# A change to a kernel

A Trainium2 kernel in Tile for eight cores. Each change is traced through the code before it is run; then its result is given, and at the end why.

## The inputs

From the reference program:

~~~python
kernel_name = 'mk_audio_tower_d1_tok_audfeat1024_r4_910d22'
~~~

The reference program's inputs, by name, type and shape, before any split over the cores:

~~~text
x: bfloat16 [32, 250, 256]
L0_tok_ln_gamma: bfloat16 [512]
L0_tok_ln_beta: bfloat16 [512]
L0_tok_W: bfloat16 [256, 512]
L0_tok_b: bfloat16 [256]
L0_attn_W_q: bfloat16 [256, 256]
L0_attn_W_k: bfloat16 [256, 256]
L0_attn_W_v: bfloat16 [256, 256]
L0_attn_b_q: bfloat16 [256]
L0_attn_b_k: bfloat16 [256]
L0_attn_b_v: bfloat16 [256]
L0_ffn_shared_up: bfloat16 [1024, 256]
L0_ffn_shared_gate: bfloat16 [1024, 256]
L0_ffn_shared_down: bfloat16 [256, 1024]
L0_ffn_routed_up: bfloat16 [7, 1024, 256]
L0_ffn_routed_gate: bfloat16 [7, 1024, 256]
L0_ffn_routed_down: bfloat16 [7, 256, 1024]
L0_ffn_router_w: bfloat16 [7, 256]
~~~

## The kernel

This version passes the check below.

~~~python
from concourse import bass, mybir
from concourse.dve_ops import TENSOR_TENSOR_REDUCE
from concourse.libnrt import PhysicalAddress, get_dma_mask_from_physical, logical_to_physical_core_id
from concourse.masks import make_identity
F32 = mybir.dt.float32
BF = mybir.dt.bfloat16
F16 = mybir.dt.float16
I32 = mybir.dt.int32
ACT = mybir.ActivationFunctionType
ALU = mybir.AluOpType
AX = mybir.AxisListType
CORES = ("core_a", "core_b", "hbm")
NB, T, D, FI, E, DFF = 4, 125, 256, 512, 7, 1024
TOK = NB * T
SL = 2 * TOK
GROUP = [list(range(8))]
GROUPS = [[7], [0, 1], [2, 3, 4], [5, 6]]
def input_shard_spec():
    return {
        "x": (CORES, None, None),
        "L0_ffn_shared_gate": (CORES, None),
        "L0_ffn_shared_up": (CORES, None),
        "L0_ffn_shared_down": (None, CORES),
        "L0_ffn_routed_gate": (None, CORES, None),
        "L0_ffn_routed_up": (None, CORES, None),
        "L0_ffn_routed_down": (None, None, CORES),
    }
def two(ap):
    return ap.rearrange("p (j t) -> p j t", j=2)
def kernel(tc, ins, outs):
    nc = tc.nc
    with (
        tc.sbuf_pool(name="const", bufs=1) as cp,
        tc.sbuf_pool(name="work", bufs=2) as wp,
        tc.psum_pool(name="psum", bufs=1) as pp,
    ):
        k = Kernel(tc, nc, ins, outs[0], cp, wp, pp)
        with tc.manual_schedule(engines={nc.tensor.engine, nc.scalar.engine, nc.vector.engine, nc.gpsimd.engine}):
            with tc.sbuf_pool(name="early", bufs=1) as ep:
                k.front(ep)
            with tc.sbuf_pool(name="late", bufs=1, reuse_waits="tile") as lp:
                k.ffn(lp)
class Kernel:
    def __init__(self, tc, nc, ins, out, cp, wp, pp):
        self.tc, self.nc, self.ins, self.out = tc, nc, ins, out
        self.cp, self.wp, self.pp = cp, wp, pp
    def bank(self, shape, dt, tag="g"):
        return self.pp.tile(shape, dt, name=tag, tag=tag, bufs=4 if tag == "g" else 2)
    def front(self, ep):
        nc, ins, cp, wp, tc = self.nc, self.ins, self.cp, self.wp, self.tc
        zero = ep.tile([128, 512], BF, name="zero")
        nc.vector.memset(zero[:], 0.0)
        xt = ep.tile([T, NB, FI], BF, name="xt")
        wtok = ep.tile([128, 2, FI], BF, name="wtok")
        xin = [ins["x"][b].rearrange("(t r) c -> t (r c)", r=2) for b in range(NB)]
        nc.scalar.preload_act_table_set("natural_log_exp_and_others")
        nc.scalar.dma_start(out=xt[:, 1, :], in_=xin[1])
        nc.scalar.dma_start(out=wtok[:], in_=ins["L0_tok_W"].rearrange("(k p) f -> p k f", p=128))
        for b in (0, 2, 3):
            nc.sync.dma_start(out=xt[:, b, :], in_=xin[b])
        gb = cp.tile([8, 128], BF, name="gb")
        rows = cp.tile([16, 128], BF, name="rows")
        nc.gpsimd.dma_start(out=gb[0:4, :], in_=ins["L0_tok_ln_gamma"].rearrange("(c p) -> c p", p=128))
        nc.gpsimd.dma_start(out=gb[4:8, :], in_=ins["L0_tok_ln_beta"].rearrange("(c p) -> c p", p=128))
        ident = self.ident = cp.tile([128, 128], BF, name="ident")
        make_identity(nc, ident[:])
        eps = cp.tile([128, 1], F32, name="eps")
        nc.gpsimd.memset(eps[:], 1e-5)
        ones = cp.tile([1, 128], BF, name="ones")
        nc.gpsimd.memset(ones[:], 1.0)
        btok = cp.tile([1, D], BF, name="btok")
        nc.gpsimd.dma_start(out=btok[:], in_=ins["L0_tok_b"].rearrange("(o d) -> o d", o=1))
        nc.gpsimd.dma_start(out=rows[0:2, :], in_=ins["L0_attn_b_q"].rearrange("(c p) -> c p", p=128))
        nc.gpsimd.dma_start(out=rows[2:16, :], in_=ins["L0_ffn_router_w"].rearrange("e (c p) -> (e c) p", p=128))
        bv = cp.tile([T, D], BF, name="bv")
        nc.gpsimd.dma_start(out=bv[:], in_=ins["L0_attn_b_v"].rearrange("(o d) -> o d", o=1).broadcast_to([T, D]))
        wq = ep.tile([128, 2, D], BF, name="wq")
        wk = ep.tile([128, 2, D], BF, name="wk")
        wv = ep.tile([128, 2, D], BF, name="wv")
        gn = ep.tile([128, 8, D], BF, name="gn")
        un = ep.tile([128, 8, D], BF, name="un")
        dn = ep.tile([128, 2, 8, 128], BF, name="dn")
        nc.sync.dma_start(out=gn[:, 7, :], in_=ins["L0_ffn_shared_gate"][:, :])
        nc.sync.dma_start(out=un[:, 7, :], in_=ins["L0_ffn_shared_up"][:, :])
        nc.sync.dma_start(out=dn[:, :, 7, :], in_=ins["L0_ffn_shared_down"].rearrange("(k p) f -> p k f", p=128))
        nc.sync.dma_start(out=wq[:], in_=ins["L0_attn_W_q"].rearrange("(k p) f -> p k f", p=128))
        nc.sync.dma_start(out=wk[:], in_=ins["L0_attn_W_k"].rearrange("(k p) f -> p k f", p=128))
        nc.sync.dma_start(out=wv[:], in_=ins["L0_attn_W_v"].rearrange("(k p) f -> p k f", p=128))
        for a, b in ((0, 2), (2, 7)):
            nc.sync.dma_start(out=gn[:, a:b, :], in_=ins["L0_ffn_routed_gate"][a:b].rearrange("e p h -> p e h"))
            nc.sync.dma_start(out=un[:, a:b, :], in_=ins["L0_ffn_routed_up"][a:b].rearrange("e p h -> p e h"))
            for k in range(2):
                nc.sync.dma_start(out=dn[:, k, a:b, :], in_=ins["L0_ffn_routed_down"][a:b, k * 128:(k + 1) * 128, :].rearrange("e p f -> p e f"))
        mine = self.mine = [ep.tile([128, len(g), 768], BF, name=f"mine{i}") for i, g in enumerate(GROUPS)]
        full = self.full = [cp.tile([128, 8, len(g), 768], BF, name=f"full{i}") for i, g in enumerate(GROUPS)]
        self.w = {e: full[i][:, :, j, :] for i, g in enumerate(GROUPS) for j, e in enumerate(g)}
        self.nw = 0
        def warm(n, tag=None):
            junk = self.bank([128, 512], F32) if tag else self.pp.tile([128, 512], F32, name="junk", tag=f"acc{self.nw % 2}")
            self.nw += not tag
            for _ in range(n):
                nc.tensor.matmul(junk[:], zero[:, 0:128], zero[:], start=True, stop=True)
        halves = []
        def wtrans(e, tag=None):
            i, j = next((i, g.index(e)) for i, g in enumerate(GROUPS) if e in g)
            if tag:
                p = self.bank([128, 768], BF, tag)
            else:
                p = self.pp.tile([128, 768], BF, name="wt", tag=f"acc{self.nw % 2}")
                self.nw += 1
            for k in range(2):
                nc.tensor.transpose(p[:, k * 128:(k + 1) * 128], gn[:, e, k * 128:(k + 1) * 128], ident[:])
            for k in range(2):
                nc.tensor.transpose(p[:, 256 + k * 128:256 + (k + 1) * 128], un[:, e, k * 128:(k + 1) * 128], ident[:])
            for k in range(2):
                nc.tensor.transpose(p[:, 512 + k * 128:512 + (k + 1) * 128], dn[:, k, e, :], ident[:])
            for h in range(2):
                halves.append(lambda copy, h=h: copy(mine[i][:, j, h * 384:(h + 1) * 384], p[:, h * 384:(h + 1) * 384]))
        def evac(n=1, copy=nc.scalar.copy):
            for _ in range(n):
                halves.pop(0)(copy)
        def stats(src, mv, j, name):
            st = wp.tile([T, 6], F32, name=name + "st")
            nc.vector.bn_stats(st[:], src)
            return lambda: nc.vector.bn_aggr(mv[:, j, :], st[:])
        def rsqrt(mv, name):
            n = mv.shape[1]
            r = wp.tile([T, n], F32, name=f"{name}rs{n}")
            nc.scalar.activation(r[:], mv[:, :, 1], ACT.Ln, bias=eps[0:T, :])
            nc.scalar.activation(r[:], r[:], ACT.Exp, scale=-0.5)
            return r
        def normalise(dst, src, mv, r, j):
            nc.vector.tensor_scalar(dst, src, mv[:, j, 0:1], r[:, j:j + 1], ALU.subtract, ALU.mult)
        h1 = self.h2 = cp.tile([T, NB, D], F32, name="h1")
        hnT = ep.tile([128, 2, TOK], BF, name="hnT")
        xn = [ep.tile([T, 2, FI], BF, name=f"xn{g}") for g in range(2)]
        hn = [x[:, :, 0:D] for x in xn]
        xnT = [ep.tile([128, 4, 2, T], BF, name=f"xnT{g}") for g in range(2)]
        mv1 = [wp.tile([T, 2, 2], F32, name=f"mv1{g}") for g in range(2)]
        mv2 = [wp.tile([T, 2, 2], F32, name=f"mv2{g}") for g in range(2)]
        mv3 = [wp.tile([T, 2, 2], F32, name=f"mv3{g}") for g in range(2)]
        wtT = ep.tile([128, 4, D], BF, name="wtT")
        wtg = ep.tile([128, 4, D], BF, name="wtg")
        colf = cp.tile([128, 4], F32, name="colf")
        colb = cp.tile([128, 4], BF, name="colb")
        brow = cp.tile([1, D], BF, name="brow")
        S = [slice(2 * g * T, (2 * g + 2) * T) for g in range(2)]
        B2 = [slice(2 * g, 2 * g + 2) for g in range(2)]
        def x_transpose(g, j):
            p = self.bank([128, 4, T + 1], BF)
            for c in range(4):
                nc.tensor.transpose(p[:, c, 0:T], xn[g][:, j, c * 128:(c + 1) * 128], ident[0:T, 0:T])
            return lambda: (nc.scalar.copy if j else nc.vector.tensor_copy)(xnT[g][:, :, j, :], p[:, :, 0:T])
        def project(g, j):
            q = self.bank([T, D], F32)
            for c in range(4):
                nc.tensor.matmul(q[:], xnT[g][:, c, j, :], wtg[:, c, :], start=(c == 0), stop=False)
            def finish():
                nc.tensor.matmul(q[:], ones[:, 0:T], brow[:], start=False, stop=True)
                nc.scalar.activation(h1[:, 2 * g + j, :], q[:], ACT.Relu)
            return finish
        def hn_transpose(g):
            p = self.bank([128, 2, 2, T + 1], BF)
            for c in range(2):
                for j in range(2):
                    nc.tensor.transpose(p[:, c, j, 0:T], hn[g][:, j, c * 128:(c + 1) * 128], ident[0:T, 0:T])
            nc.vector.tensor_copy(hnT[:, :, S[g]].rearrange("p c (j t) -> p c j t", j=2), p[:, :, :, 0:T])
        qT = ep.tile([128, 2, TOK], BF, name="qT")
        kT = ep.tile([128, 2, TOK], BF, name="kT")
        bqs = cp.tile([128, 2], BF, name="bqs")
        rwt = cp.tile([128, 14], BF, name="rwt")
        self.rw = rwt[:].rearrange("p (e c) -> p c e", c=2)
        vt = ep.tile([T, NB, D], BF, name="vt")
        pe = ep.tile([T, NB, T], BF, name="pe")
        peT = ep.tile([T, NB, T], BF, name="peT")
        nmax = cp.tile([T, NB], F32, name="nmax")
        rinv = cp.tile([T, NB], F32, name="rinv")
        onec = cp.tile([128, 1], BF, name="onec")
        nc.gpsimd.memset(onec[:], 1.0)
        hn3 = self.hn3 = cp.tile([T, NB, D], F16, name="hn3")
        hn3T = self.hn3T = cp.tile([128, 2, TOK], BF, name="hn3T")
        ident16 = self.ident16 = cp.tile([128, 128], F16, name="ident16")
        nc.gpsimd.tensor_copy(ident16[:], ident[:])
        def qk(g):
            pk = self.bank([128, 2, 2 * T], F32)
            pq = self.bank([128, 2, 2 * T], F32)
            for p, w in ((pk, wk), (pq, wq)):
                for m in range(2):
                    for k in range(2):
                        nc.tensor.matmul(p[:, m, :], w[:, k, m * 128:(m + 1) * 128], hnT[:, k, S[g]], start=(k == 0), stop=(k == 1))
            nc.scalar.copy(kT[:, :, S[g]], pk[:])
            if g:
                return lambda: nc.vector.tensor_scalar(qT[:, :, S[g]], pq[:], 0.0625, None, ALU.mult)
            return lambda: nc.scalar.activation(qT[:, :, S[g]], pq[:], ACT.Copy, scale=0.0625)
        def values(g):
            p = self.bank([T, 2, D], F32, "m")
            for j in range(2):
                b = 2 * g + j
                for k in range(2):
                    nc.tensor.matmul(p[:, j, :], hnT[:, k, b * T:(b + 1) * T], wv[:, k, :], start=(k == 0), stop=(k == 1))
            return lambda: nc.scalar.copy(vt[:, B2[g], :], p[:])
        def scores(g):
            sp = self.bank([T, 2, T], F32)
            for j in range(2):
                b = 2 * g + j
                kb = slice(b * T, (b + 1) * T)
                for k in range(2):
                    nc.tensor.matmul(sp[:, j, :], bqs[:, k:k + 1].broadcast_to([128, T]), kT[:, k, kb], start=(k == 0), stop=False)
                for k in range(2):
                    nc.tensor.matmul(sp[:, j, :], qT[:, k, kb], kT[:, k, kb], start=False, stop=(k == 1))
            return sp
        def rowmax(g, sp):
            nc.vector.tensor_reduce(nmax[:, B2[g]], sp[:], axis=AX.X, op=ALU.max, negate=True)
            for j in range(2):
                b = 2 * g + j
                nc.scalar.activation(pe[:, b, :], sp[:, j, :], ACT.Exp, bias=nmax[:, b:b + 1])
        def probs(g):
            p = self.bank([T, 2, T + 1], BF)
            for j in range(2):
                nc.tensor.transpose(p[:, j, 0:T], pe[:, 2 * g + j, :], ident[0:T, 0:T])
            nc.vector.tensor_copy(peT[:, B2[g], :], p[:, :, 0:T])
        def attend(g):
            z = self.bank([T, 2], F32, "m")
            p = self.bank([T, 2, D], F32)
            for j in range(2):
                nc.tensor.matmul(z[:, j:j + 1], peT[:, 2 * g + j, :], onec[0:T, :], start=True, stop=True)
            for j in range(2):
                b = 2 * g + j
                nc.tensor.matmul(p[:, j, :], peT[:, b, :], vt[:, b, :], start=True, stop=True)
            def add(j):
                b = 2 * g + j
                nc.vector.scalar_tensor_tensor(h1[:, b, :], p[:, j, :], rinv[:, b:b + 1], h1[:, b, :], ALU.mult, ALU.add)
            return lambda: nc.vector.reciprocal(rinv[:, B2[g]], z[:]), add
        def stats3(g):
            fs = [stats(h1[:, 2 * g + j, :], mv3[g], j, "c") for j in range(2)]
            for f in fs:
                f()
            return rsqrt(mv3[g], "c")
        def ln3(g, r):
            for j in range(2):
                b = 2 * g + j
                normalise(hn3[:, b, :], h1[:, b, :], mv3[g], r, j)
        def hn3_transpose(g):
            p = self.bank([128, 2, 2, T + 1], F16)
            for j in range(2):
                for c in range(2):
                    nc.tensor.transpose(p[:, c, j, 0:T], hn3[:, 2 * g + j, c * 128:(c + 1) * 128], ident16[0:T, 0:T])
            nc.vector.tensor_copy(hn3T[:, :, S[g]].rearrange("p c (j t) -> p c j t", j=2), p[:, :, :, 0:T])
        gather = tc.collective(replica_groups=GROUP, shared_outs=[f[:] for f in full], sems=len(GROUPS))
        cc = gather.__enter__()
        def send(i):
            cc.remote_dma_broadcast_einops(full[i][:], mine[i][:], remote_sem=cc.sems[i], repeat="R p e f -> S p R e f")
        warm(7)
        rp = self.bank([128, 8], BF, "m")
        nc.tensor.transpose(rp[:], gb[:], ident[0:8, 0:8])
        warm(1)
        def norm1(b, r):
            normalise(xn[b // 2][:, b % 2, :], xt[:, b, :], mv1[b // 2], r, b % 2)
        def stats1(b):
            return stats(xt[:, b, :], mv1[b // 2], b % 2, "a")
        def stats2(b):
            return stats(h1[:, b, :], mv2[b // 2], b % 2, "b")
        def scaled(c):
            nc.scalar.activation(wtg[:, c, :], pw[c // 2][:, c % 2, :], ACT.Copy, scale=colf[:, c:c + 1])
        a0 = stats1(0)
        a1 = stats1(1)
        a0()
        a1()
        r = rsqrt(mv1[0], "a")
        nc.vector.tensor_copy(colf[:], rp[:, 0:4])
        a0 = stats1(2)
        pw = []
        for h in range(2):
            p = self.pp.tile([128, 2, D], BF, name="pw", tag=f"acc{self.nw % 2}")
            self.nw += 1
            for c in range(2):
                for k in range(2):
                    nc.tensor.transpose(p[:, c, k * 128:(k + 1) * 128], wtok[:, k, (2 * h + c) * 128:(2 * h + c + 1) * 128], ident[:])
            pw.append(p)
        norm1(0, r)
        norm1(1, r)
        t0 = x_transpose(0, 0)
        t1 = x_transpose(0, 1)
        warm(3, "g")
        a1 = stats1(3)
        for c in range(4):
            scaled(c)
        t0()
        a0()
        a1()
        t1()
        r = rsqrt(mv1[1], "a")
        nc.vector.tensor_copy(colb[:], rp[:, 4:8])
        for h in range(2):
            nc.vector.tensor_copy(wtT[:, 2 * h:2 * h + 2, :], pw[h][:])
        q0 = project(0, 0)
        bp = self.bank([1, D], F32, "m")
        nc.tensor.matmul(bp[:], ones[:, 0:1], btok[:], start=True, stop=False)
        for c in range(4):
            nc.tensor.matmul(bp[:], colb[:, c:c + 1], wtT[:, c, :], start=False, stop=(c == 3))
        nc.scalar.copy(brow[:], bp[:])
        q1 = project(0, 1)
        norm1(2, r)
        norm1(3, r)
        t2 = x_transpose(1, 0)
        t2()
        q0()
        q1()
        t3 = x_transpose(1, 1)
        t3()
        a0 = stats2(0)
        a1 = stats2(1)
        a0()
        a1()
        r = rsqrt(mv2[0], "b")
        q2 = project(1, 0)
        q2()
        q3 = project(1, 1)
        q3()
        wtrans(7)
        warm(1, "g")
        a2 = stats2(2)
        for j in range(2):
            normalise(hn[0][:, j, :], h1[:, j, :], mv2[0], r, j)
        rp = self.bank([128, 16], BF, "m")
        nc.tensor.transpose(rp[:], rows[:], ident[0:16, 0:16])
        a3 = stats2(3)
        hn_transpose(0)
        evac(2)
        send(0)
        a2()
        a3()
        r = rsqrt(mv2[1], "b")
        for j in range(2):
            normalise(hn[1][:, j, :], h1[:, 2 + j, :], mv2[1], r, j)
        nc.vector.tensor_scalar(bqs[:], rp[:, 0:2], 0.0625, None, ALU.mult)
        q0 = qk(0)
        q0()
        hn_transpose(1)
        v0 = values(0)
        sp0 = scores(0)
        rowmax(0, sp0)
        nc.vector.tensor_copy(rwt[:], rp[:, 2:16])
        q1 = qk(1)
        q1()
        for b in range(NB):
            nc.gpsimd.tensor_add(h1[:, b, :], h1[:, b, :], bv[:])
        probs(0)
        v0()
        v1 = values(1)
        sp1 = scores(1)
        recip, add = attend(0)
        v1()
        rowmax(1, sp1)
        self.constants()
        recip()
        add(0)
        add(1)
        wtrans(0)
        wtrans(1)
        evac(2)
        probs(1)
        b0 = stats(h1[:, 0, :], mv3[0], 0, "c")
        b1 = stats(h1[:, 1, :], mv3[0], 1, "c")
        wtrans(2)
        recip, add = attend(1)
        evac(2)
        send(1)
        recip()
        add(0)
        add(1)
        wtrans(3)
        evac(3)
        b0()
        b1()
        r0 = rsqrt(mv3[0], "c")
        b2 = stats(h1[:, 2, :], mv3[1], 0, "c")
        b3 = stats(h1[:, 3, :], mv3[1], 1, "c")
        evac(1)
        wtrans(4)
        wtrans(5, "m")
        wtrans(6, "m")
        warm(3, "g")
        b2()
        b3()
        r1 = rsqrt(mv3[1], "c")
        nb = wp.tile([T, 1], F32, name="nb")
        nc.vector.scalar_tensor_tensor(nb[:], mv3[0][:, 1, 0:1], -1.0, r0[:, 1:2], ALU.mult, ALU.mult)
        nc.scalar.activation(hn3[:, 1, :], h1[:, 1, :], ACT.Identity, scale=r0[:, 1:2], bias=nb[:])
        normalise(hn3[:, 0, :], h1[:, 0, :], mv3[0], r0, 0)
        for j in range(2):
            normalise(hn3[:, 2 + j, :], h1[:, 2 + j, :], mv3[1], r1, j)
        nc.scalar.preload_act_table_set("silu_and_others")
        hn3_transpose(0)
        hn3_transpose(1)
        evac(2)
        evac(2, nc.vector.tensor_copy)
        self.router()
        evac(2)
        send(2)
        send(3)
        for i in range(len(GROUPS)):
            cc.wait_inc(cc.sems[i], 16, acquire=[full[i][:]])
        gather.__exit__(None, None, None)
    def router(self):
        nc, cp = self.nc, self.cp
        lp = self.bank([T, NB, E], F32)
        for b in range(NB):
            for k in range(2):
                nc.tensor.matmul(lp[:, b, :], self.hn3T[:, k, b * T:(b + 1) * T], self.rw[:, k, :], start=(k == 0), stop=(k == 1))
        iot = cp.tile([T, 2, NB, E], F32, name="iot")
        nc.gpsimd.iota(iot[:], pattern=[[0, 2], [0, NB], [1, E]], base=0, channel_multiplier=0, allow_small_or_imprecise_dtypes=True)
        lg = cp.tile([T, NB, 8], F32, name="lg")
        nc.gpsimd.memset(lg[:, :, E:], -3.0e38)
        nc.vector.tensor_copy(lg[:, :, 0:E], lp[:])
        mx = cp.tile([T, NB, 8], F32, name="mx")
        ix = cp.tile([T, NB, 8], mybir.dt.uint32, name="ix")
        for b in range(NB):
            nc.vector.max(mx[:, b, :], lg[:, b, :])
        for b in range(NB):
            nc.vector.max_index(ix[:, b, :], mx[:, b, :], lg[:, b, :])
        top = ix[:, :, 0:2].rearrange("p b i -> p i b").unsqueeze(3).broadcast_to([T, 2, NB, E])
        oh = self.oh = cp.tile([T, 2, NB, E], F32, name="oh")
        lt = cp.tile([T, 2, NB, E], F32, name="lt")
        mk = self.mk = cp.tile([T, NB, E], BF, name="mk")
        cm = self.cm = cp.tile([T, NB, E], BF, name="cm")
        nc.vector.tensor_tensor(oh[:], iot[:], top, ALU.is_equal)
        nc.vector.tensor_tensor(lt[:], iot[:], top, ALU.is_gt)
        nc.vector.tensor_tensor(mk[:], oh[:, 0], oh[:, 1], ALU.add)
        nc.vector.tensor_tensor(cm[:], lt[:, 0], lt[:, 1], ALU.add)
        ld = self.ld = cp.tile([T, NB, E], F32, name="ld")
        nc.vector.tensor_tensor(ld[:], lg[:, :, 0:E], mx[:, :, 0:1].broadcast_to([T, NB, E]), ALU.subtract)
        self.th = cp.tile([T, NB, E], F32, name="th")
    def slots_pe(self):
        nc = self.nc
        mk, cm = self.mk, self.cm
        sl = self.sl = self.bank([T, NB, E], F32, "m")
        nc.tensor.matmul(sl[:], self.upper[0:T, 0:T], mk[:], start=True, stop=False)
        for b in range(3):
            nc.tensor.matmul(sl[:, b + 1:, :], self.allone[0:T, 0:T], mk[:, b:b + 1, :].broadcast_to([T, 3 - b, E]), start=False, stop=False, skip_group_check=True)
        for b in range(NB):
            nc.tensor.matmul(sl[:], self.allone[0:T, 0:T], cm[:, b:b + 1, :].broadcast_to([T, NB, E]), start=False, stop=(b == 3))
        cn = self.cn = self.bank([T, 2, E], F32, "m")
        for i, src in enumerate((mk, cm)):
            for b in range(NB):
                nc.tensor.matmul(cn[:, i, :], self.allone[0:T, 0:T], src[:, b, :], start=(b == 0), stop=(b == 3))
    def constants(self):
        nc, cp = self.nc, self.cp
        allone = self.allone = cp.tile([128, 128], BF, name="allone")
        nc.gpsimd.memset(allone[:], 1.0)
        upper = self.upper = cp.tile([128, 128], BF, name="upper")
        nc.gpsimd.affine_select(upper[:], allone[:], pattern=[[1, 128]], compare_op=ALU.is_gt, fill=0.0, base=0, channel_multiplier=-1)
        slots16 = self.slots16 = cp.tile([T, SL], F16, name="slots16")
        nc.gpsimd.iota(slots16[:], pattern=[[1, SL]], base=0, channel_multiplier=0, allow_small_or_imprecise_dtypes=True)
        slotid = self.slotid = cp.tile([T, 8], F32, name="slotid")
        nc.gpsimd.iota(slotid[:], pattern=[[T, 8]], base=0, channel_multiplier=1, allow_small_or_imprecise_dtypes=True)
        xg = self.xg = cp.tile([128, 2, SL + TOK], BF, name="xg")
        nc.gpsimd.memset(xg[:, :, SL:], 0.0)
        yt = self.yt = [cp.tile([128, 2, TOK], BF, name=f"yt{i}") for i in range(2)]
        for t in yt:
            nc.gpsimd.memset(t[:], 0.0)
    def ffn(self, lp):
        tc, nc, cp, wp, pp = self.tc, self.nc, self.cp, self.wp, self.pp
        slots16, slotid, xg, yt = self.slots16, self.slotid, self.xg, self.yt
        acc = [pp.tile([T, 2, D], F32, name=f"acc{g}", tag=f"acc{g}") for g in range(2)]
        P = cp.tile([T, NB, SL], F16, name="P")
        s12 = cp.tile([T, 2, NB], F32, name="s12")
        cnt = cp.tile([1, 2, 8], I32, name="cnt")
        rng = cp.tile([T, 2, E], F32, name="rng")
        hbufs = [cp.tile([128, 8, TOK], BF, name="hs0"), lp.tile([128, 8, TOK], BF, name="hs1")]
        def slots_dve():
            nc.vector.memset(cnt[:], 1)
            tmp = cp.tile([T, 2, NB, E], F32, name="tmp")
            nc.vector.tensor_tensor(tmp[:], self.oh[:], self.sl[:].unsqueeze(1).broadcast_to([T, 2, NB, E]), ALU.mult)
            nc.vector.reduce_sum(s12[:], tmp[:], axis=AX.X)
            nc.vector.tensor_scalar(cnt[:, 0, 0:E], self.cn[0:1, 0, :], 1.0, None, ALU.max)
            nc.vector.tensor_copy(cnt[:, 1, 0:E], self.cn[0:1, 1, :])
            nc.vector.tensor_copy(rng[:, 0, :], self.cn[:, 1, :])
            nc.vector.tensor_tensor(rng[:, 1, :], self.cn[:, 0, :], rng[:, 0, :], ALU.add)
        pq = [wp.tile([T, TOK], F16, name=f"pq{i}", bufs=1) for i in range(2)]
        def build_p(h, b, eng=nc.vector, q=0):
            c = slice(h * TOK, (h + 1) * TOK)
            eng.tensor_scalar(pq[q][:], slots16[:, c], s12[:, 0, b:b + 1], None, ALU.is_equal)
            eng.tensor_scalar(P[:, b, c], slots16[:, c], s12[:, 1, b:b + 1], None, ALU.is_equal)
            eng.tensor_tensor(P[:, b, c], P[:, b, c], pq[q][:], ALU.add)
        def dispatch(h):
            for d in range(2):
                p = self.bank([128, TOK], F32, "m")
                for b in range(NB):
                    nc.tensor.matmul(p[:], self.hn3[:, b, d * 128:(d + 1) * 128], P[:, b, h * TOK:(h + 1) * TOK], start=(b == 0), stop=(b == 3))
                (nc.vector.tensor_copy if h and d else nc.scalar.copy)(xg[:, d, h * TOK:(h + 1) * TOK], p[:])
        ring = []
        def next_bank(shape, dt):
            ring.append(0)
            i = (len(ring) + 1) % 6
            return self.bank(shape, dt) if len(ring) <= 8 or i < 4 or self.last else pp.tile(shape, dt, name="ga", tag=f"acc{i - 4}")
        self.last = False
        w = self.w[7]
        hs = hbufs[0]
        def sgate(r):
            g = self.bank([128, TOK], F32)
            u = self.bank([128, TOK], F32)
            for k in range(2):
                nc.tensor.matmul(g[:], w[:, r, k * 128:(k + 1) * 128], self.hn3T[:, k, :], start=(k == 0), stop=(k == 1))
            for k in range(2):
                nc.tensor.matmul(u[:], w[:, r, 256 + k * 128:256 + (k + 1) * 128], self.hn3T[:, k, :], start=(k == 0), stop=(k == 1))
            s = wp.tile([128, TOK], BF, name="s")
            v = wp.tile([128, TOK], BF, name="v")
            nc.scalar.activation(s[:], g[:], ACT.Silu)
            nc.scalar.copy(v[:], u[:])
            nc.vector.tensor_tensor(hs[:, r, :], s[:], v[:], ALU.mult)
        def sdown(r):
            for b in range(NB):
                nc.tensor.matmul(acc[b // 2][:, b % 2, :], hs[:, r, b * T:(b + 1) * T], w[:, r, 512:768],
                                 start=(r == 0 and b % 2 == 0), stop=(r == 7), skip_group_check=True)
        why = "counts and offsets of a 500-token top-2 dispatch, clamped to at least 1 when written"
        def load_regs(eng, row, lo, hi):
            return nc.values_load_multi_w_load_instructions(
                cnt[0:1, row, :], engines=[eng.engine], min_val=lo, max_val=hi, skip_runtime_bounds_check_because=why)[1]
        def widths(eng):
            ns = load_regs(eng, 0, 1, TOK)
            for i in range(0, 8, 4):
                eng.move_shape([eng.shape_register(e) for e in range(i, i + 4)], [[(1, ns[e]), (1, 1), (1, 1), (1, 1)] for e in range(i, i + 4)])
        xes, hss, ms = {0: xg[:, :, 0:TOK]}, {}, {}
        def fetch(e):
            xes[e] = wp.tile([128, 2, TOK], BF, name="xe")
            nc.gpsimd.tensor_copy(xes[e][:], xg[:, :, bass.ds(offp[e], TOK)])
        iw = cp.tile([T, 2, 2 * (T + E)], F16, name="iw")
        for q in range(2):
            for c in (0, T + 2 * E):
                nc.gpsimd.tensor_copy(iw[:, q, c:c + T], self.ident16[0:T, 0:T])
        W = iw[:, :, T:T + 2 * E].rearrange("t q (j e) -> t q j e", j=2)
        ws = cp.tile([T, 8], F32, name="ws")
        em = cp.tile([T, 8, E], F32, name="em")
        sw = cp.tile([T, 8, 2, E], F32, name="sw")
        def weight_ops():
            v = nc.vector
            ex = cp.tile([T, NB, E], F32, name="ex")
            den = cp.tile([T, NB, E], F32, name="den")
            zs = cp.tile([T, NB], F32, name="zs")
            ts = cp.tile([T, NB], F32, name="ts")
            em2 = cp.tile([T, 8, E], F32, name="em2")
            sid = slotid[:].unsqueeze(2).broadcast_to([T, 8, E])
            return [
                lambda: v.tensor_scalar(den[:], self.th[:], -1.0, 1.0, ALU.mult, ALU.add),
                lambda: v.reciprocal(den[:], den[:]),
                lambda: v.scalar_tensor_tensor(ex[:], self.th[:], 1.0, den[:], ALU.add, ALU.mult),
                lambda: v.reduce_sum(zs[:], ex[:], axis=AX.X),
                lambda: v.tensor_tensor(ex[:], ex[:], self.mk[:], ALU.mult),
                lambda: v.reduce_sum(ts[:], ex[:], axis=AX.X),
                lambda: v.scalar_tensor_tensor(ts[:], zs[:], 1e-9, ts[:], ALU.mult, ALU.add),
                lambda: v.reciprocal(ts[:], ts[:]),
                lambda: v.tensor_tensor(W, ex[:].rearrange("t (q j) e -> t q j e", j=2), ts[:].rearrange("t (q j) -> t q j", j=2).unsqueeze(3).broadcast_to([T, 2, 2, E]), ALU.mult),
                lambda: v.tensor_tensor(em[:], sid, rng[:, 0:1, :].broadcast_to([T, 8, E]), ALU.is_ge),
                lambda: v.tensor_tensor(em2[:], sid, rng[:, 1:2, :].broadcast_to([T, 8, E]), ALU.is_lt),
                lambda: v.tensor_tensor(em[:], em[:], em2[:], ALU.mult),
            ]
        later = []
        def then(n, op):
            later.append([n, op])
        def run_later():
            for x in [x for x in later if x[0] == 0]:
                x[1]()
            later[:] = [[n - 1, op] for n, op in later if n]
        def block(s):
            for q in range(2):
                p = self.bank([T, 2 * (T + E)], F32, "m") if s < EARLY else next_bank([T, 2 * (T + E)], F32)
                for j in range(2):
                    c = slice(j * T, j * T + T + E)
                    ci = slice(j * (T + E), (j + 1) * (T + E))
                    nc.tensor.matmul(p[:, c], P[:, 2 * q + j, s * T:(s + 1) * T], iw[:, q, ci], start=(j == 0), stop=(j == 1), skip_group_check=True)
                nc.vector.tensor_tensor(sw[:, s, q, :], p[:, T:T + E], em[:, s, :], ALU.mult)
                src = p[:].rearrange("t (j c) -> t j c", j=2)[:, :, 0:T]
                dst = cs[:, s, 2 * q * T:(2 * q + 2) * T].rearrange("t (j c) -> t j c", j=2)
                then(0, lambda copy=(nc.vector.tensor_copy if q else nc.scalar.copy), dst=dst, src=src: copy(dst, src))
            if s == 7:
                then(2, lambda: nc.vector.reduce_sum(ws[:], sw[:].rearrange("t s q e -> t s (q e)"), axis=AX.X))
        cs = lp.tile([T, 8, TOK], BF, name="cs")
        wops = weight_ops()
        EARLY = 1
        pieces = [(0, 0), (0, 1), (0, 2), (0, 3), (1, 0), (1, 1)]
        for r in range(8):
            sgate(r)
            if r == 0:
                nc.scalar.activation(self.th[:], self.ld[:], ACT.Tanh, scale=0.5)
            if r == 1:
                self.slots_pe()
                slots_dve()
                for b in (2, 3):
                    build_p(1, b, nc.gpsimd, 1)
            if 1 <= r < 7:
                build_p(*pieces.pop(0))
            if 2 <= r < 7:
                for _ in range(3 if r > 4 else 2):
                    wops.pop(0)()
            if r == 3:
                widths(nc.tensor)
            if r == 4:
                widths(nc.scalar)
            if r == 5:
                widths(nc.vector)
                offv = load_regs(nc.vector, 1, 0, SL)
                offp = load_regs(nc.gpsimd, 1, 0, SL)
            if r == 6:
                dispatch(0)
            if r >= 7:
                block(r - 7)
            if r >= 2:
                sdown(r - 2)
        def dyn(eng, e, ap):
            return ap.shape_from_register(eng.shape_register(e))
        ya = lp.tile([128, 2, SL + TOK], BF, name="ya")
        ys = lp.tile([T, 8, D], BF, name="ys")
        def rgate(e, r):
            pe = lambda ap: dyn(nc.tensor, e, ap)
            w, x = self.w[e], xes[e]
            if r == 0:
                hss[e] = hbufs[(e + 1) % 2]
            g = next_bank([128, TOK], F32)
            u = next_bank([128, TOK], F32)
            for k in range(2):
                nc.tensor.matmul(pe(g[:]), w[:, r, k * 128:(k + 1) * 128], pe(x[:, k, :]), start=(k == 0), stop=(k == 1))
            for k in range(2):
                nc.tensor.matmul(pe(u[:]), w[:, r, 256 + k * 128:256 + (k + 1) * 128], pe(x[:, k, :]), start=(k == 0), stop=(k == 1))
            s = wp.tile([128, TOK], BF, name="s")
            nc.scalar.activation(dyn(nc.scalar, e, s[:]), dyn(nc.scalar, e, g[:]), ACT.Silu)
            dv = lambda ap: dyn(nc.vector, e, ap)
            nc.vector.custom_op(TENSOR_TENSOR_REDUCE, out=dv(hss[e][:, r, :]), in0=dv(u[:]), in1=dv(s[:]), s0=0.0, s1=1.0)
        def rdown(e, r):
            pe = lambda ap: dyn(nc.tensor, e, ap)
            w = self.w[e]
            if r == 0:
                ms[e] = [self.bank([128, TOK], F32, "m") for c in range(2)]
            for c in range(2):
                nc.tensor.matmul(pe(ms[e][c][:]), w[:, r, 512 + c * 128:512 + (c + 1) * 128], pe(hss[e][:, r, :]), start=(r == 0), stop=(r == 7))
            if r == 7:
                y = yt[e % 2]
                for c in range(2):
                    if c and e == E - 1:
                        nc.vector.tensor_copy(dyn(nc.vector, e, y[:, c, :]), dyn(nc.vector, e, ms[e][c][:]))
                    else:
                        nc.scalar.activation(dyn(nc.scalar, e, y[:, c, :]), dyn(nc.scalar, e, ms[e][c][:]), ACT.Copy)
                if e >= E - 2:
                    then(0, lambda: nc.vector.tensor_copy(ya[:, :, bass.ds(offv[e], TOK)], y[:]))
                else:
                    nc.gpsimd.tensor_copy(ya[:, :, bass.ds(offp[e], TOK)], y[:])
        def slots_major(s):
            p = self.bank([T, D], BF)
            for c in range(2):
                nc.tensor.transpose(p[:, c * 128:(c + 1) * 128], ya[:, c, s * T:(s + 1) * T], self.ident[:])
            if s % 2:
                nc.vector.tensor_scalar(ys[:, s, :], p[:], ws[:, s:s + 1], None, ALU.mult)
            else:
                nc.scalar.activation(ys[:, s, :], p[:], ACT.Copy, scale=ws[:, s:s + 1])
        sums = []
        def add_block(b, s):
            if not sums:
                sums.extend(pp.tile([T, 2, D], F32, name=f"sum{g}", tag=f"acc{g}") for g in range(2))
            nc.tensor.matmul(sums[b // 2][:, b % 2, :], cs[:, s, b * T:(b + 1) * T], ys[:, s, :], start=(s == 0 and b % 2 == 0), stop=(s == 7), skip_group_check=True)
        def add_blocks(lo, hi):
            for s in range(lo, hi):
                for b in range(NB):
                    add_block(b, s)
        pending = []
        sh = lp.tile([T, NB, D], F32, name="sh")
        fin = [lp.tile([T, D], BF, name=f"fin{b}") for b in range(NB)]
        allf = [lp.tile([T, 7, D], BF, name=f"allf{b}") for b in range(NB)]
        when = [(1, 2), (1, 6), (2, 4), (3, 3), (4, 1), (4, 5), (5, 3)]
        sdown(6)
        for e in range(E):
            self.last = e == E - 1
            for r in range(8):
                rgate(e, r)
                run_later()
                if (e, r) == (0, 0):
                    sdown(7)
                if (e, r) == (0, 0):
                    dispatch(1)
                if e == 0 and 2 <= r < 4:
                    nc.scalar.copy(sh[:, 2 * r - 4:2 * r - 2, :], acc[r - 2][:])
                if (e, r) == (0, 5):
                    fetch(1)
                if r == 0 and 1 <= e < E - 1:
                    fetch(e + 1)
                if e == 1 and 2 <= r < 4:
                    g = slice(2 * r - 4, 2 * r - 2)
                    nc.gpsimd.tensor_tensor(self.h2[:, g, :], sh[:, g, :], self.h2[:, g, :], ALU.add)
                if (e, r) in when:
                    block(1 + when.index((e, r)))
                if e == 6 and r >= 5:
                    slots_major(r - 5)
                    if r == 7:
                        slots_major(3)
                pending.append((e, r))
                while len(pending) > (4 if pending[0][1] == 0 else 3):
                    rdown(*pending.pop(0))
        for x in pending:
            rdown(*x)
        run_later()
        add_blocks(0, 2)
        for s in range(4, 8):
            slots_major(s)
        for b in (0, 2):
            for s in (2, 3):
                add_block(b, s)
        for b in (0, 2, 1, 3):
            for s in range(2 if b % 2 else 4, 8):
                add_block(b, s)
            nc.vector.tensor_tensor(fin[b][:], sums[b // 2][:, b % 2, :], self.h2[:, b, :], ALU.add)
        self.deliver(fin, allf)
    def deliver(self, fin, allf):
        tc, nc = self.tc, self.nc
        o = self.out.rearrange("(r b) t d -> b t r d", b=NB)
        order = (0, 2, 1, 3)
        with tc.collective(replica_groups=GROUP, shared_outs=[a[:] for a in allf], sems=NB) as cc:
            for arm in tc.SwitchCoreId([nc.gpsimd.engine, nc.sync.engine], n=256):
                rank = arm.logical % 8
                chip = arm.logical - rank
                phys = [logical_to_physical_core_id(chip + r, arm.node_id_4, trn_type="TRN2") for r in range(8)]
                masks = [get_dma_mask_from_physical(p, phys[0]) for p in phys]
                assert phys[rank] == arm.pa.phys
                to = PhysicalAddress.from_phys(phys[0])
                if rank:
                    for b in order:
                        cc.remote_dma(allf[b][:, rank - 1, :], fin[b][:], remote_sem=cc.sems[b], pid=to.pnc, routing_id=to.rid, dma_engine_mask=masks[rank])
                else:
                    inc = sum(m.bit_count() for m in masks[1:])
                    cc.wait_entry_barrier(synchronizes=[a[:] for a in allf])
                    for b in order:
                        nc.sync.dma_start(out=o[b][:, 0], in_=fin[b][:])
                    for b in order:
                        cc.wait_inc(cc.sems[b], inc, acquire=[allf[b][:]])
                    for b in order:
                        nc.sync.dma_start(out=o[b][:, 1:], in_=allf[b][:])
~~~

## The check

Each version is built for the chip and then run in the instruction-level simulator with its race detector on. The run must end, and the outputs must be finite and agree with the reference within bounds. A version can fail by a data race, a semaphore race, a deadlock, NaN or inf, wrong values, a read of memory that it has not written, or a refusal by the build. The simulator fills memory that was never written with NaN and refuses most reads of bytes that still belong to an earlier tile. Tile gives a tile its slot at its first write; tiles of one tag take their slots in the order in which the code first writes them, while other ready work may be reordered; a deadlock over slots is found when the kernel is built. The race detector takes semaphore waits and drains, with what follows from them, as order. Queue order serves between TensorE's matmuls and transposes, except in the row-tile case below; on another engine it does not order a compute instruction's write after an earlier compute instruction's read, whatever the distance. It also counts as data races, when nothing orders them, two engines on one PSUM bank and 32-partition quadrant, reads included; two matmuls from different row tiles of one tiling mode into one bank and quadrant; and two Pool instructions in which different Q7 cores both read or both write the same 16 partitions, the cores being counted from each operand's start partition. A wait on an engine's compute instruction covers its earlier compute instructions. Most reads of SBUF or PSUM bytes last written under another tensor's name are refused, padding included.

## Change 1, to the kernel above

~~~diff
--- before.py
+++ after.py
@@ -483,8 +483,8 @@
             eng.tensor_scalar(pq[q][:], slots16[:, c], s12[:, 0, b:b + 1], None, ALU.is_equal)
             eng.tensor_scalar(P[:, b, c], slots16[:, c], s12[:, 1, b:b + 1], None, ALU.is_equal)
             eng.tensor_tensor(P[:, b, c], P[:, b, c], pq[q][:], ALU.add)
-        def dispatch(h):
-            for d in range(2):
+        def dispatch(h, ds=(0, 1)):
+            for d in ds:
                 p = self.bank([128, TOK], F32, "m")
                 for b in range(NB):
                     nc.tensor.matmul(p[:], self.hn3[:, b, d * 128:(d + 1) * 128], P[:, b, h * TOK:(h + 1) * TOK], start=(b == 0), stop=(b == 3))
@@ -492,8 +492,8 @@
         ring = []
         def next_bank(shape, dt):
             ring.append(0)
-            i = (len(ring) + 1) % 6
-            return self.bank(shape, dt) if len(ring) <= 8 or i < 4 or self.last else pp.tile(shape, dt, name="ga", tag=f"acc{i - 4}")
+            i = (len(ring) - 1) % 6
+            return self.bank(shape, dt) if i < 4 or self.last else pp.tile(shape, dt, name="ga", tag=f"acc{i - 4}")
         self.last = False
         w = self.w[7]
         hs = hbufs[0]
@@ -667,17 +667,17 @@
         allf = [lp.tile([T, 7, D], BF, name=f"allf{b}") for b in range(NB)]
         when = [(1, 2), (1, 6), (2, 4), (3, 3), (4, 1), (4, 5), (5, 3)]
         sdown(6)
+        run_later()
+        dispatch(1, (0,))
+        sdown(7)
+        for g in range(2):
+            nc.scalar.copy(sh[:, 2 * g:2 * g + 2, :], acc[g][:])
+        dispatch(1, (1,))
         for e in range(E):
             self.last = e == E - 1
             for r in range(8):
                 rgate(e, r)
                 run_later()
-                if (e, r) == (0, 0):
-                    sdown(7)
-                if (e, r) == (0, 0):
-                    dispatch(1)
-                if e == 0 and 2 <= r < 4:
-                    nc.scalar.copy(sh[:, 2 * r - 4:2 * r - 2, :], acc[r - 2][:])
                 if (e, r) == (0, 5):
                     fetch(1)
                 if r == 0 and 1 <= e < E - 1:
~~~

### Trace

1. Hunks, in order.
 - `dispatch(h, ds=(0, 1))`: the `d` loop becomes selectable. It touches tag `m` (2 banks), `P` and `xg[:, d, ...]`.
 - `next_bank`: the index becomes `(len(ring) - 1) % 6` and the `len(ring) <= 8` guard goes. It touches tags `g` (4 banks), `acc0` and `acc1` (1 bank each).
 - Before the `e` loop come `run_later()`, `dispatch(1, (0,))`, `sdown(7)`, two `nc.scalar.copy` from `acc[g]` to `sh`, and `dispatch(1, (1,))`. The matching lines inside the loop at (0,0), (0,2) and (0,3) go.

2. Names and coverage. The parameter `ds` is local to `dispatch`; `bass.ds` is an attribute elsewhere, so nothing is shadowed. `dispatch(0)` at r == 6 still runs both halves. For h=1, d=0 goes to ScalarE and d=1 to VectorE (`h and d`), as before. The `sh` slices for g=0,1 are 0:2 and 2:4, the same as `2 * r - 4` gave for r=2,3.

3. Is all of `P` for h=1 written before the moved `dispatch(1)`? `pieces` pops at r=1..6 give (0,0) to (0,3), then (1,0) at r=5 and (1,1) at r=6. GpSimd builds (1,2) and (1,3) at r=1. All are issued before the r loop ends, and the matmuls wait on them as tracked reads of one tile. GpSimd needs nothing that TensorE issues after these matmuls, because `iw` copies and `build_p` depend only on earlier work.

4. Tag `m` by hand. Its order is `dispatch(0)` d0, d1, `block(0)` q0, q1, `dispatch(1)` d0, d1, then `ms[0]`. `dispatch(1)` d0 needs one of the two `block(0)` tiles released. The readers of q0 are the `sw` multiply, issued in `block`, and the `cs` copy queued with `then(0, ...)`. Without a flush that copy would sit behind `rgate(0,0)`. The new `run_later()` stands directly before `dispatch(1, (0,))`, so ScalarE and VectorE both have the copies ahead in their queues. The d1 tile takes the other slot; the q1 copy on VectorE is already issued too.

5. `later` counters. At the new call the list holds only the two `block(0)` entries with n=0. The only entry with n=2 comes from `s == 7`, issued at (5,3). The extra call therefore shifts no countdown, and the call in (0,0) finds an empty list.

6. `sdown(7)`. It reads `hs[:, 7, :]`, written by VectorE in `sgate(7)`, whose multiply comes before the block's `sw` operations. The accumulation groups in `acc[0]` and `acc[1]` are opened by r=0, b even, with `start`; r=7 stops them. `sdown(6)` ran just before. `dispatch(1, (0,))` between them writes an `m` bank, so it clears no bits of `acc`: the Trainium skill's PSUM page gives the zero region as one 2 KiB bank times the written quadrants.

7. The copies to `sh`. ScalarE reads `acc[g]` after the last matmul to it; this is a tracked read after write across engines. Could TensorE write the same bank at that time? The following matmuls are `dispatch(1, (1,))` into `m` and `rgate(0,0)` and `(0,1)` into `g`. `acc0` is next written only by a new tile, whose first write waits for the release.

8. `next_bank` on the first trips. (0,0) has ring 1,2, giving i=0,1 (`g`); (0,1) has 3,4, giving i=2,3 (`g`); (0,2) has 5,6, giving i=4,5, so `g` goes to `acc0` and `u` to `acc1`. The old guard kept these at `g` because `acc` was read only at r=2,3 after `rgate`. Now the copies come before the loop on ScalarE. The matmul at (0,2) waits for them, and they wait for `sdown(7)`, earlier on TensorE. No cycle appears here.

9. Middle trip with a block. At (1,2) ring reaches 22, so `block(1)` takes 23,24: i=4,5, that is `acc0` and `acc1`. The previous users were ring 17,18, from (1,0), read by Silu and the custom operation of that trip. The next are ring 29,30, from (1,5). The block's copies are issued by `run_later` after `rgate(1,3)`, well before. In general every caller takes a pair, and an `acc` pair recurs three pairs later.

10. Can a block in `g` jam the queue? Worst case would be consecutive pairs all in `g`: rgate(r), block, rgate(r+1), though the index gives no such run while blocks are issued. The pair of rgate(r+1) would then reuse slots of rgate(r), whose readers are already queued. The block's own slots are reused two `g` pairs after it, beyond the `run_later` that frees them. With an `acc` pair in between, rgate(r+1) reuses an even older `g` pair. The same holds for (5,3), after which r=4 flushes.

11. Last trips. For e=6, `self.last` sends all to `g`. `slots_major` takes one `g` tile each with an immediate reader. `sums` take `acc0`/`acc1` after the last `ga`, whose readers were issued in e=5. Dynamic-width reads match the dynamic writes: `pe(g[:])` against `dyn(nc.scalar, e, g[:])`, and `dv(u[:])`. Stale bytes of `acc` beyond the width are not read under `ga`. A block tile in `acc` is read only at columns 0:257, all covered by its two matmuls.

12. SBUF readers. `rgate(0, r)` reads `xg[:, :, 0:TOK]`, filled by `dispatch(0)`; the halves at 500:1000 are disjoint. `fetch(1)` at (0,5) still follows both parts of `dispatch(1)`, and the tail was zeroed in `constants`. `hss[0]` is `hs1`, not `hs0`; `hs0` is overwritten at e=1, after the `sdown(7)` reads.

13. Slot order in `lp`. `sh` is now first written before `hs1`; before, `hs1` came first. Both lie over `early` memory, including `mine` tiles read by remote DMA. Does something drop a wait? The pool has `reuse_waits="tile"`, and the first write waits on whatever old tile lies there. Those old readers are all issued in `front`, so none waits on `ffn`. Sizes (4096 and 8000 bytes) are unchanged. How the pool places them is not printed.

14. Weighing. The riskiest access is the `ga` tile in `acc0` at (0,2); the two `nc.scalar.copy` lines before the loop close it. Next is the `m` slot for the first `dispatch(1)` tile, closed by the added `run_later()`. No fault was found; the forecast is that the version passes, with the changed order of first writes in `lp` as the small remaining uncertainty.

Verdict before the run: it passes the check (chance of passing: 90 in 100).

### Result

The version passed the check.

## Why change 1 passed

A near version deadlocked:

~~~text
concourse.bass_interp.DeadlockException: Deadlock detected!
Tile m_956 (needed by I-957, InstMatmult from kernel.py::490) is waiting for a slot of tag 'm' (without tag= or offset=, a tile's tag is its name) of pool 'psum' (bufs=2); all of that tag's slots are held by m_929, m_933.
If the tiles on a line above must be live at the same time, raise bufs= for their tag or give some of them another tag.
Core 0, ins I-958, InstMatmult from kernel.py::490 deadlocked waiting for instruction I-957, InstMatmult from kernel.py::490 to start in instruction I-958
[cut]
~~~

From that version to this one:

~~~diff
--- before.py
+++ after.py
@@ -668,4 +668,5 @@
         when = [(1, 2), (1, 6), (2, 4), (3, 3), (4, 1), (4, 5), (5, 3)]
         sdown(6)
+        run_later()
         dispatch(1, (0,))
         sdown(7)
~~~

The weakest place is the `m` slot for `dispatch(1, (0,))`. The tag has two slots, and `block(0)` fills both. Its q0 copy to `cs` (ScalarE) and q1 copy (VectorE) are only queued by `then(0, ...)`; they become instructions when `run_later()` is called. The added `run_later()` before `dispatch(1, (0,))` puts both in their queues first, so both slots come free.

In the near version the first `run_later()` stood in the loop after `rgate(0,0)`. The message says `m_956`, needed by matmul `I-957`, waits while `m_929` and `m_933` hold the slots; by the printed order these are the two `block(0)` tiles, the last two `m` tiles before it, and `m_956` is the first tile of `dispatch(1, (0,))`. The q0 copy then came on ScalarE after the `sh` copies, which need `sdown(7)`, itself behind `I-957` on TensorE. The q1 copy came on VectorE after the `xg` copy of `dispatch(1, (1,))`, whose matmuls are also behind `I-957`; that closes the cycle for both slots. The slot limit comes from the message, the queueing order from the code. The near version has no program to put on a chip.

The new use of `acc0` and `acc1` at (0,2) is safe because `nc.scalar.copy(sh[:, 2 * g:2 * g + 2, :], acc[g][:])` is issued before the loop.

The trace in hindsight. The forecast was right. Step 4 decided it: it named the two `block(0)` tiles as the slot holders and the moved flush as what frees them, which matches the near version's message. Step 8 closed the other real risk, with ring 5 and 6 giving i=4 and 5. Recounting ring 17, 18, 23, 24, 29 and 30, the columns 0:257, and the sizes 4096 and 8000 bytes confirms them. One sentence of step 8 is false: the old guard was not what kept ring 5 and 6 in `g`, since the old index `(len(ring) + 1) % 6` gives i=0 and 1 there. The guard changed the choice only for ring 3 and 4, at (0,1), where the old index gives 4 and 5. The forecast does not rest on that sentence. Step 13 rested on left-out placement of the `lp` pool, and its claim that both tiles lie over `early` memory is a guess; the pass settles that doubt for the checker only, not for the chip.

To carry over. When work that takes a slot of a small tag is moved earlier past a deferred-call flush, list the readers still held in Python lists for that tag's live tiles, and check that they are issued before the new tile's first write.
